# A change to a kernel

A Trainium2 kernel in raw Bass. Each change is traced through the code before it is run; then its result is given, and at the end why.

## The inputs

The reference program's inputs, by name, type and shape:

~~~text
L0_attn_x: float32 [4, 1024, 128]
L0_attn_conv_w: float32 [128, 1, 4]
L0_attn_conv_b: float32 [128]
L0_attn_x_proj_dt_w: float32 [64, 128]
L0_attn_dt_proj_w: float32 [128, 64]
L0_attn_dt_proj_b: float32 [128]
L0_attn_B_proj_w: float32 [16, 128]
L0_attn_C_proj_w: float32 [16, 128]
L0_attn_A_log: float32 [128, 16]
L0_attn_D_param: float32 [128]
L0_ffn_gate_w: float32 [8, 128]
L0_ffn_gate_b: float32 [8]
L0_ffn_w1: float32 [8, 128, 176]
L0_ffn_b1: float32 [8, 176]
L0_ffn_w3: float32 [8, 128, 176]
L0_ffn_b3: float32 [8, 176]
L0_ffn_w2: float32 [8, 176, 128]
L0_ffn_b2: float32 [8, 128]
L0_ffn_sw1: float32 [128, 176]
L0_ffn_sb1: float32 [176]
L0_ffn_sw3: float32 [128, 176]
L0_ffn_sb3: float32 [176]
L0_ffn_sw2: float32 [176, 128]
L0_ffn_sb2: float32 [128]
L0_c: float32 [4, 128]
L0_wmod: float32 [128, 768]
~~~

## The kernel

This version passes the check below. Parts that the changes do not touch are left out, as marked.

~~~python
from contextlib import ExitStack
import concourse.bass as bass
from concourse import mybir
ALU = mybir.AluOpType
ACT = mybir.ActivationFunctionType
AX = mybir.AxisListType
F32 = mybir.dt.float32
BF16 = mybir.dt.bfloat16
U32 = mybir.dt.uint32
F32R = mybir.dt.float32r
HIGH_BITS = 0xFFFFF000
P = 128
CH = 512
SUB = CH // P
NB = 4
L = 1024
NCH = NB * L // CH
NS = 16
TAPS = 4
R = 64
E = 8
H = 176
HR = E * H
HA = HR + H
JR = HR // P
JA = -(-HA // P)
LAST = HA - (JA - 1) * P
EPS = 1e-5
HRING = 4
HP = 3
assert HR % P == 0
def width(j):
    return P if j < JA - 1 else LAST
class Chunk:
    def __init__(self, off, i=None, mult=0):
        self.off, self.i, self.mult = off, i, mult
        self.par = off % 2
    def plus(self, d):
        return Chunk(self.off + d, self.i, self.mult)
    def count(self, per, extra):
        v = self.off * per + extra
        return v if self.i is None else self.i * (self.mult * per) + v
EARLY = 8
SLOT_STATES = {1: 8, 3: 9, 5: 10, 7: 11, 9: 12, 10: 13, 11: 14, 12: 15}
assert EARLY + len(SLOT_STATES) == NS
DECAYS_0, DECAYS_1, DECAYS_2 = 4, 9, 14
AT_HT, AT_CONV, AT_SILU, AT_ENDS, AT_SPLIT, AT_SOFT, AT_MID = 3, 3, 7, 8, 9, 10, 11
ROUTER_STAGES = 14
STEPS = NCH + 2
def ring_order(number):
    scan, experts = number < NCH, number >= 2
    out = [("N", n) for n in range(EARLY)] if scan else []
    for slot in range(1, JA + 1):
        if experts and slot <= JR:
            out.append(("R", slot - 1))
        if scan and slot in SLOT_STATES:
            out.append(("N", SLOT_STATES[slot]))
    return out
def ring_start(number):
    return sum(len(ring_order(n)) for n in range(number))
def adaln_kernel(nc, x, conv_w, conv_b, xdt_w, dt_w, dt_b, b_w, c_w, a_log, d_par, gate_w, gate_b,
# ... lines 62 to 64 left out
    c_dram = nc.dram_tensor("c_scratch", (2, NS, CH), F32).ap()
    with ExitStack() as ctx:
        def sb(name, shape, dt=F32):
            return ctx.enter_context(nc.sbuf_tensor(name, shape, dt))
        def bank(name, dt=F32):
            return ctx.enter_context(nc.psum_tensor(name, [P, CH], dt))
        def sem(name):
            return ctx.enter_context(nc.semaphore(name))
# ... lines 73 to 90 left out
        convw_sb = sb("convw_sb", [P, TAPS])
# ... lines 92 to 113 left out
        x_sb = sb("x_sb", [P, 2, SUB, P])
        stats = sb("stats", [P, 2, SUB, 6])
        mv = sb("mv", [P, 2, SUB, 2])
        ve = sb("ve", [P, 2, SUB])
        half = sb("half", [P, SUB])
        r0 = sb("r0", [P, 2, SUB])
        nt = sb("nt", [P, 2, 2, SUB])
        rstd = sb("rstd", [P, 2, SUB])
        xn = sb("xn", [P, 2, SUB, P])
        h_t = sb("h_t", [P, 2, TAPS - 1 + CH])
        cv = sb("cv", [P, 2, CH])
        e_one, miss = cv[:, 0, :], cv[:, 1, :]
        xc = sb("xc", [P, 2, CH])
        z_abs = sb("z_abs", [P, CH])
        z_pos = sb("z_pos", [P, CH])
# ... lines 129 to 132 left out
        b_split = sb("b_split", [96, 2, CH], BF16)
        b_rest = sb("b_rest", [96, CH])
# ... lines 135 to 145 left out
        x2, o_sb = mix_work[:, 0:2, :], mix_work[:, 2:4, :]
# ... lines 147 to 178 left out
        misc_t = misc[:, :].rearrange("p (s d) -> p s d", s=SUB)
        names = """w_in wr_in w2_in wm_in vz x_in ones_set id_set idb_set selz sel_s selp sel_e iota_set halo_set
        vecT vec_ready projT proj_ready bcw_ready cond_ready condT condt_ready dtT dtt_ready stepw_ps stepw_ready
        mod_ps mod_ready mod_a mod_b mods_ready aexp_ready aneg_ready b2_a b2_b b2_c b2_ready modp_set modm_set modt_set modg_set
        st1 mv1 ve1 r1 nt1 rstd1 xn1 xnT1 ht_ready halo conv_step conv_ready xc_ready zdt_ready zdt_abs zdt_used
        eneg_ready eone_ready lone_ready lzero_ready miss_ready dt_ready u_ready bcp_ready bhi_ready crow_ready
        brest_ready bmid_ready b_ready c_dram_in decay_ready
        bb_ready ub_done scan_done carry_done cmul acc_step acc_ready
        x_used x2_ready x2_done diag_set mods_b st2 mv2 ve2 r2 nt2 rstd2 xn2 xnT2 h2_ready hh_ready h2s_ready whi_ready wsplit_ready half_set base_ready lg_ready nmax_ready ls_ready
        ge_ready gsum_ready grec_ready score_ready biased_ready top_ready topi_ready topf_ready hot_ready hots_ready
        rw_ready rwh_ready rwr_ready rwm_ready r3_ready rwT_ready rwt_ready
        p3_ready u3_done p1_ready z_done s_done rwb_ready hg_done w2_done v2_ready out_ps out_ready
        st_out"""
        S = {n: sem(n) for n in names.split()}
        (w_in, wr_in, w2_in, wm_in, vz, x_in, ones_set, id_set, idb_set, selz, sel_s, selp, sel_e, iota_set,
         halo_set, vecT, vec_ready, projT, proj_ready, bcw_ready, cond_ready, condT, condt_ready, dtT, dtt_ready,
         stepw_ps, stepw_ready, mod_ps, mod_ready, mod_a, mod_b, mods_ready, aexp_ready, aneg_ready, b2_a, b2_b,
         b2_c, b2_ready, modp_set, modm_set, modt_set, modg_set, st1, mv1, ve1, r1, nt1, rstd1, xn1, xnT1, ht_ready, halo, conv_step,
         conv_ready, xc_ready, zdt_ready, zdt_abs, zdt_used, eneg_ready, eone_ready, lone_ready, lzero_ready, miss_ready,
         dt_ready, u_ready, bcp_ready, bhi_ready, crow_ready, brest_ready, bmid_ready, b_ready,
         c_dram_in, decay_ready, bb_ready, ub_done, scan_done, carry_done, cmul, acc_step, acc_ready,
         x_used, x2_ready, x2_done, diag_set, mods_b, st2, mv2, ve2, r2, nt2, rstd2, xn2, xnT2, h2_ready, hh_ready, h2s_ready, whi_ready, wsplit_ready, half_set, base_ready, lg_ready, nmax_ready,
         ls_ready, ge_ready, gsum_ready, grec_ready, score_ready, biased_ready, top_ready, topi_ready, topf_ready,
         hot_ready, hots_ready, rw_ready, rwh_ready, rwr_ready, rwm_ready, r3_ready, rwT_ready, rwt_ready,
         p3_ready, u3_done, p1_ready, z_done, s_done, rwb_ready, hg_done, w2_done, v2_ready, out_ps,
# ... lines 204 to 206 left out
        def alone(eng):
            eng.nop(nofuse=True)
        def run(eng, step):
            step(0, Chunk(0))
            step(1, Chunk(1))
            with eng.Fori(0, (NCH - 4) // 2) as i:
                step(2, Chunk(2, i, 2))
                step(3, Chunk(3, i, 2))
            for number in range(NCH - 2, STEPS):
                step(number, Chunk(number))
        def stages(number):
            return number < NCH - 1, number < NCH, 1 <= number <= NCH, number >= 2
        @block.sync
        def _(sp):
            def rows(dst, src, s):
                sp.dma_start(dst, src).then_inc(s, 16)
            def one(v):
                return v.rearrange("(a n) -> a n", a=1)
# ... lines 225 to 270 left out
            def step(number, c):
                prep, scan, head, experts = stages(number)
                if prep:
                    load_x(c.plus(1))
                    save_c(c.plus(1))
                    for g in range(4):
                        spread_c(c.plus(1), g)
                if experts:
                    store(c.plus(-2))
            run(sp, step)
        @block.gpsimd
        def _(pool):
# ... lines 283 to 304 left out
            flat = sel_expert[:, :, :].rearrange("r j m -> r (j m)")
            pool.tensor_tensor(flat, sel_part[:, 0, :], sel_part[:, 1, :], ALU.add).then_inc(sel_e, 1)
            pool.wait_ge(sel_e, 1)
            pool.tensor_tensor(flat, flat, sel_part[:, 2, :], ALU.add).then_inc(sel_e, 1)
            pool.memset(half[:, :], -0.5).then_inc(half_set, 1)
            pool.iota(iota_f[:, :], [[1, E]], base=0, channel_multiplier=0,
                      allow_small_or_imprecise_dtypes=True).then_inc(iota_set, 1)
            def state(k, n):
                if n == 1 and (k.i is not None or k.off):
                    pool.wait_ge(acc_step, k.count(NS - 1, 0))
                pool.wait_ge(scan_done, k.count(NS, n + 1))
                if n % 4 == 0:
                    pool.wait_ge(c_in[n // 4], k.count(16, 16))
                h = h_s[:, n % HRING, :]
                if k.par == 0:
                    alone(pool)
                    pool.tensor_copy(carry[:, n:n + 1], h[:, CH - 1:CH]).then_inc(carry_done, 1)
                dst = acc[:, k.par, :] if n == 0 else hc[:, n % 2, :]
                if n >= 3:
                    pool.wait_ge(acc_step, k.count(NS - 1, n - 2))
                pool.tensor_tensor(dst, h, c_all[:, n, :], ALU.mult).then_inc(cmul, 1)
            def add(k, n):
                pool.wait_ge(cmul, k.count(NS, n + 1))
                if n >= 2:
                    pool.wait_ge(acc_step, k.count(NS - 1, n - 1))
                a = acc[:, k.par, :]
                pool.tensor_tensor(a, a, hc[:, n % 2, :], ALU.add).then_inc(acc_step, 1)
            def rsqrt_start(k, which, ve_sem, r_sem):
                pool.wait_ge(ve_sem, k.count(1, 1))
                pool.tensor_tensor(r0[:, which, :], ve[:, which, :], half[:, :], ALU.pow).then_inc(r_sem, 1)
            pool.wait_ge(half_set, 1)
            rsqrt_start(Chunk(0), 0, ve1, r1)
            def step(number, c):
                prep, scan, head, experts = stages(number)
                for n in range(NS):
                    if scan:
                        state(c, n)
                        if n >= 2:
                            add(c, n - 1)
                    if n == 1 and head:
                        rsqrt_start(c.plus(-1), 1, ve2, r2)
                    if n == 3 and prep:
                        rsqrt_start(c.plus(1), 0, ve1, r1)
                if scan:
                    add(c, NS - 1)
            run(pool, step)
        @block.scalar
        def _(act):
# ... lines 353 to 357 left out
            act.dma_start(dt_rows[:, :], dt_w).then_inc(wm_in, 16)
            act.dma_start(convw_sb[:, :], conv_w.rearrange("d a t -> d (a t)")).then_inc(wm_in, 16)
            act.dma_start(alog_sb[:, :], a_log).then_inc(wm_in, 16)
            act.dma_start(gateb_sb[:, :], gate_b.rearrange("(a n) -> a n", a=1).broadcast_to([P, E]))\
# ... lines 362 to 367 left out
            act.activation(a_exp[:, :], alog_sb[:, :], ACT.Exp).then_inc(aexp_ready, 1)
            def load_table(func):
                return act.activation(probe[:, :], some, func)
            def modulate_prep(k):
                act.wait_ge(xnT1, k.count(1, 1))
                act.wait_ge(modp_set, (k.off // 2 + 1) if k.i is None else k.i + k.off // 2 + 1)
                act.activation(h_t[:, k.par, TAPS - 1:], misc[:, :], ACT.Identity, bias=mod_prep[:, 0:1],
                               scale=mod_prep[:, 1:2]).then_inc(ht_ready, 1)
            def conv_silu(k):
                act.wait_ge(conv_ready, k.count(1, 1))
                act.activation(xc[:, k.par, :], cv[:, 1, :], ACT.Silu, bias=vec[:, CONVB:CONVB + 1])\
                   .then_inc(xc_ready, 1)
            def softplus_ends(k):
                bias = vec[:, DTB:DTB + 1]
                act.wait_ge(zdt_ready, k.count(1, 1))
                act.activation(z_abs[:, :], misc[:, :], ACT.Abs, bias=bias).then_inc(zdt_abs, 1)
                act.activation(z_pos[:, :], misc[:, :], ACT.Relu, bias=bias).then_inc(zdt_used, 1)
            def softplus(k):
                act.wait_ge(zdt_abs, k.count(1, 1))
                act.activation(e_neg[:, :], z_abs[:, :], ACT.Exp, scale=-1.0).then_inc(eneg_ready, 1)
                act.wait_ge(eneg_ready, k.count(1, 1))
                act.activation(e_one, e_neg[:, :], ACT.Identity, bias=1.0).then_inc(eone_ready, 1)
                act.wait_ge(eone_ready, k.count(1, 1))
                act.activation(l_one[:, :], e_one, ACT.Ln).then_inc(lone_ready, 1)
            def split_high(k):
                act.wait_ge(bcp_ready, k.count(1, 1))
                act.activation(b_split[:, k.par, :], misc[0:96, :], ACT.Copy).then_inc(bhi_ready, 1)
                act.activation(c_rows[:, :], misc[0:32, :], ACT.Copy).then_inc(crow_ready, 1)
            def split_mid(k):
                act.wait_ge(brest_ready, k.count(1, 1))
                for lo, hi in ((32, 64), (64, 96)):
                    act.activation(b_split[lo:hi, k.par, :], b_rest[lo:hi, :], ACT.Copy).then_inc(bmid_ready, 1)
            def decays(k, first, end):
                if first == 0:
                    act.wait_ge(dt_ready, k.count(1, 1))
                    if k.i is None and k.off == 0:
                        act.wait_ge(mod_ps, 1)
                        act.wait_ge(sel_e, 2)
                for n in range(first, end):
                    if k.i is not None or k.off:
                        act.wait_ge(scan_done, k.count(NS, n + 1 - NS))
                    act.activation(decay[:, n, :], dt_sb[:, :], ACT.Exp, scale=a_neg[:, n:n + 1])\
                       .then_inc(decay_ready, 1)
            def u3_tile(k, j):
                m = width(j)
                act.wait_ge(p3_ready, k.count(JA, j + 1))
                if j >= 2:
                    act.wait_ge(z_done, k.count(JA, j - 1))
                act.activation(u3[0:m, j % 2, :], p3_bank[0:m, :], ACT.Identity, bias=vec[0:m, B3 + j:B3 + j + 1])\
                   .then_inc(u3_done, 1)
# ... lines 418 to 428 left out
            act.wait_ge(aneg_ready, 1)
            some = vec[:, 0:1]
            act.wait_ge(vec_ready, 1)
            modulate_prep(Chunk(0))
            conv_silu(Chunk(0))
            softplus_ends(Chunk(0))
            split_high(Chunk(0))
            split_mid(Chunk(0))
            softplus(Chunk(0))
            def step(number, c):
# ... lines 439 to 443 left out
                    u3_tile(f, 1)
                if head:
                    act.wait_ge(x2_ready, g.count(1, 1))
                    act.wait_ge(st2, g.count(1, 1))
                    act.activation(x2[:, g.par, :], misc[:, :], ACT.Copy).then_inc(x2_done, 1)
                if scan:
                    decays(c, DECAYS_1, DECAYS_2)
                if head:
                    act.wait_ge(modm_set, (g.off // 2 + 1) if g.i is None else g.i + g.off // 2 + 1)
                    act.wait_ge(xnT2, g.count(1, 1))
                    act.activation(h2_t[:, :], misc[:, :], ACT.Identity, bias=mod_head[:, 0:1],
                                   scale=mod_head[:, 1:2]).then_inc(h2_ready, 1)
                if scan:
                    decays(c, DECAYS_2, NS)
                load_table(ACT.Silu)
                for slot in range(1, JA + 1):
                    if experts:
# ... lines 461 to 463 left out
                    if prep:
                        if slot == AT_HT:
                            modulate_prep(p)
                        if slot == AT_SILU:
                            conv_silu(p)
                        if slot == AT_ENDS:
                            softplus_ends(p)
                        if slot == AT_SPLIT:
                            split_high(p)
                    if slot == AT_SOFT and head:
                        act.wait_ge(ls_ready, g.count(1, 1))
                        act.activation(ge[:, :, :], ls[:, :, :], ACT.Exp).then_inc(ge_ready, 1)
                    if slot == AT_SOFT and prep:
# ... lines 477 to 481 left out
                if experts:
                    act.wait_ge(w2_done, f.count(JA, JA))
                    act.activation(v2, y_bank[:, :], ACT.Identity, bias=mod_tail[:, 1:2],
                                   scale=mod_tail[:, 0:1]).then_inc(v2_ready, 1)
                if head:
                    u3_tile(g, 0)
# ... lines 488 to 501 left out
        def _(pe):
# ... lines 503 to 523 left out
            def tok_to_feat(src):
                for s in range(SUB):
                    mm = pe.transpose(misc[:, s * P:(s + 1) * P], src[:, s, :], ident[:, :])
                return mm
            def add_transposed(src, diag, last):
                for s in range(SUB):
                    mm = pe.matmul(misc[:, s * P:(s + 1) * P], src[:, s * P:(s + 1) * P], diag,
                                   start=False, stop=last and s == SUB - 1)
                return mm
            def step_sizes(k):
                pe.wait_ge(xc_ready, k.count(1, 1))
                pe.wait_ge(ht_ready, k.count(1, 1))
                pe.matmul(misc[:, :], step_w[:, :], xc[:, k.par, :], start=True, stop=True).then_inc(zdt_ready, 1)
# ... lines 537 to 556 left out
            def step(number, c):
# ... lines 558 to 572 left out
                def state(n):
                    if not scan:
                        return
                    to = ring("N", n)
                    pe.matmul(to[:, :], sel_state[:, n, :], b_split[:, c.par, :], start=True, stop=True)\
                      .then_inc(bb_ready, 1)
                def weight(j):
                    pe.matmul(ring("R", j)[:, :], sel_expert[:, j, :], rw_t[:, f.par, :], start=True, stop=True)\
                      .then_inc(rwb_ready, 1)
# ... lines 582 to 602 left out
                if head:
                    pe.wait_ge(diag_set, (g.off // 2 + 1) if g.i is None else g.i + g.off // 2 + 1)
                    pe.wait_ge(out_ready, f.count(1, 1) if number > 1 else 1)
                    pe.matmul(misc[:, :], ident[:, :], x_sb[:, g.par, :, :].rearrange("p s d -> p (s d)"),
                              start=True, stop=False).then_inc(x_used, 1)
                    add_transposed(xc[:, g.par, :], gate_diag[:, 1, :], False)
                state(3)
                if experts:
                    experts_in(f, 1)
                if head:
                    pe.wait_ge(acc_step, g.count(NS - 1, NS - 1))
                    add_transposed(acc[:, g.par, :], gate_diag[:, 0, :], True).then_inc(x2_ready, 1)
                state(4)
                state(5)
                if head:
                    pe.wait_ge(xn2, g.count(1, 1))
                    pe.wait_ge(x2_done, g.count(1, 1))
                    tok_to_feat(xn[:, 1, :, :]).then_inc(xnT2, 1)
                for n in range(6, EARLY):
                    state(n)
                if head:
                    pe.wait_ge(h2_ready, g.count(1, 1))
                    for s in range(SUB):
                        mm = pe.matmul(misc[:, s * E:(s + 1) * E], h2_t[:, s * P:(s + 1) * P],
                                       proj_t[:, 2 * NS:2 * NS + E], start=True, stop=True)
                    mm.then_inc(lg_ready, 1)
                for slot in range(1, JA + 1):
                    if experts:
# ... lines 631 to 690 left out
        def _(dve):
# ... lines 692 to 729 left out
            dve.tensor_scalar(mods[:, :, 7], mods[:, :, 6], vec[:, SB2:SB2 + 1], None, ALU.mult)\
               .then_inc(mods_ready, 1)
            dve.tensor_scalar(mods[:, :, 3], mods[:, :, 2], vec[:, DPAR:DPAR + 1], None, ALU.mult).then_inc(mods_b, 1)
            dve.wait_ge(mods_ready, 1)
            dve.wait_ge(mods_b, 1)
            dve.tensor_copy(mod_prep[:, :], mods[:, 0, 0:2]).then_inc(modp_set, 1)
            dve.wait_ge(wm_in, 16 * 13)
            dve.tensor_copy(b2_part[:, 0, :], b2_rows[:, :]).then_inc(b2_a, 1)
            dve.wait_ge(b2_a, 1)
            dve.tensor_tensor(b2_rest[:, :], b2_rows[:, :], b2_part[:, 0, :], ALU.subtract).then_inc(b2_b, 1)
            dve.wait_ge(b2_b, 1)
            dve.tensor_copy(b2_part[:, 1, :], b2_rest[:, :]).then_inc(b2_c, 1)
            dve.wait_ge(b2_c, 1)
            dve.tensor_tensor(b2_part[:, 2, :], b2_rest[:, :], b2_part[:, 1, :], ALU.subtract).then_inc(b2_ready, 1)
            dve.wait_ge(iota_set, 1)
            def moments(k, which, src, s_stats, s_mv, s_ve):
                for s in range(SUB):
                    st = dve.bn_stats(stats[:, which, s, :], src[:, s, :])
                st.then_inc(s_stats, 1)
                dve.wait_ge(s_stats, k.count(1, 1))
                alone(dve)
                for s in range(SUB):
                    ag = dve.bn_aggr(mv[:, which, s, :], stats[:, which, s, :])
                ag.then_inc(s_mv, 1)
                dve.wait_ge(s_mv, k.count(1, 1))
                dve.tensor_scalar(ve[:, which, :], mv[:, which, :, 1], EPS, None, ALU.add).then_inc(s_ve, 1)
            def normalise(k, which, src, s_r, s_nt, s_rstd, s_xn):
                dve.wait_ge(s_r, k.count(1, 1))
                t = nt[:, which, :, :]
                dve.tensor_tensor(t[:, 0, :], r0[:, which, :], r0[:, which, :], ALU.mult).then_inc(s_nt, 1)
                dve.wait_ge(s_nt, k.count(2, 1))
                dve.scalar_tensor_tensor(t[:, 1, :], t[:, 0, :], -0.5, ve[:, which, :], ALU.mult, ALU.mult)\
                   .then_inc(s_nt, 1)
                dve.wait_ge(s_nt, k.count(2, 2))
                dve.scalar_tensor_tensor(rstd[:, which, :], t[:, 1, :], 1.5, r0[:, which, :], ALU.add, ALU.mult)\
                   .then_inc(s_rstd, 1)
                dve.wait_ge(s_rstd, k.count(1, 1))
                for s in range(SUB):
                    ts = dve.tensor_scalar(xn[:, which, s, :], src[:, s, :], mv[:, which, s, 0:1],
                                           rstd[:, which, s:s + 1], ALU.subtract, ALU.mult)
                ts.then_inc(s_xn, 1)
            def prep_moments(k):
                dve.wait_ge(x_in, k.count(16, 16))
                moments(k, 0, x_sb[:, k.par, :, :], st1, mv1, ve1)
            def prep_normalise(k):
                normalise(k, 0, x_sb[:, k.par, :, :], r1, nt1, rstd1, xn1)
            def convolve(k, t):
                h = h_t[:, k.par, :]
                if t == 0:
                    dve.wait_ge(ht_ready, k.count(1, 1))
                    if k.par == 1:
                        dve.tensor_copy(h[:, 0:TAPS - 1], h_t[:, 0, CH:CH + TAPS - 1]).then_inc(halo, 1)
                        dve.wait_ge(halo, (k.off // 2 + 1) if k.i is None else k.i + k.off // 2 + 1)
                    dve.tensor_scalar(cv[:, 0, :], h[:, 0:CH], convw_sb[:, 0:1], None, ALU.mult)\
                       .then_inc(conv_step, 1)
                else:
                    dve.wait_ge(conv_step, k.count(3, t))
                    dve.scalar_tensor_tensor(cv[:, t % 2, :], h[:, t:t + CH], convw_sb[:, t:t + 1],
                                             cv[:, (t - 1) % 2, :], ALU.mult, ALU.add)\
                       .then_inc(conv_step if t < TAPS - 1 else conv_ready, 1)
            def step_miss(k):
                dve.wait_ge(eone_ready, k.count(1, 1))
                dve.scalar_tensor_tensor(miss, e_one, 1.0, e_neg[:, :], ALU.subtract, ALU.subtract)\
                   .then_inc(miss_ready, 1)
            def step_base(k):
                dve.wait_ge(miss_ready, k.count(1, 1))
                dve.tensor_tensor(z_pos[:, :], z_pos[:, :], miss, ALU.subtract).then_inc(base_ready, 1)
            def step_size(k):
                dve.wait_ge(lone_ready, k.count(1, 1))
                dve.scalar_tensor_tensor(l_one[:, :], e_one, 1.0, l_one[:, :], ALU.is_gt, ALU.mult)\
                   .then_inc(lzero_ready, 1)
                dve.wait_ge(base_ready, k.count(1, 1))
                if k.i is not None or k.off:
                    dve.wait_ge(decay_ready, k.count(NS, 0))
                dve.wait_ge(lzero_ready, k.count(1, 1))
                dve.tensor_tensor(dt_sb[:, :], l_one[:, :], z_pos[:, :], ALU.add).then_inc(dt_ready, 1)
            def scan_input(k):
                dve.wait_ge(dt_ready, k.count(1, 1))
                dve.tensor_tensor(u_sb[:, k.par, :], dt_sb[:, :], xc[:, k.par, :], ALU.mult).then_inc(u_ready, 1)
            def b_remainder(k):
                dve.wait_ge(bhi_ready, k.count(1, 1))
                dve.wait_ge(crow_ready, k.count(1, 1))
                dve.tensor_tensor(b_rest[:, :], misc[0:96, :], b_split[:, k.par, :], ALU.subtract)\
                   .then_inc(brest_ready, 1)
            def b_low(k):
                dve.wait_ge(bmid_ready, k.count(2, 2))
                low = b_split[64:96, k.par, :]
                dve.tensor_tensor(low, b_rest[64:96, :], low, ALU.subtract).then_inc(b_ready, 1)
            prep_moments(Chunk(0))
            prep_normalise(Chunk(0))
            for t in range(TAPS):
                convolve(Chunk(0), t)
            b_remainder(Chunk(0))
            b_low(Chunk(0))
            step_miss(Chunk(0))
            step_base(Chunk(0))
            step_size(Chunk(0))
            scan_input(Chunk(0))
            def step(number, c):
# ... lines 829 to 832 left out
                def spread(kind, n):
                    return bc_bank[(start + order.index((kind, n))) % 2]
                def scan_state(n):
                    if not scan:
                        return
                    dve.wait_ge(ub_done, c.count(NS, n + 1))
                    dve.wait_ge(decay_ready, c.count(NS, n + 1))
                    if n >= HRING or number:
                        dve.wait_ge(cmul, c.count(NS, n - HRING + 1))
                    first = 0.0
                    if c.par == 1:
                        dve.wait_ge(carry_done, (c.off // 2 * NS + n + 1) if c.i is None
                                    else c.i * NS + (c.off // 2 * NS + n + 1))
                        first = carry[:, n:n + 1]
                    dve.tensor_tensor_scan(h_s[:, n % HRING, :], decay[:, n, :], in_bank[n % 2][:, :],
                                           first, ALU.mult, ALU.add).then_inc(scan_done, 1)
                def state_input(n):
                    if not scan:
                        return
                    if n == 0:
                        dve.wait_ge(u_ready, c.count(1, 1))
                    dve.wait_ge(bb_ready, c.count(NS, n + 1))
                    if n >= 2 or number:
                        dve.wait_ge(scan_done, c.count(NS, n - 1))
                    dve.tensor_tensor(in_bank[n % 2][:, :], u_sb[:, c.par, :], spread("N", n)[:, :], ALU.mult)\
                       .then_inc(ub_done, 1)
                def hidden(j):
                    if not experts:
                        return
                    m = width(j)
                    dve.wait_ge(u3_done, f.count(JA, j + 1))
                    dve.wait_ge(p1_ready, f.count(JA, j + 1))
                    if j >= 2:
                        dve.wait_ge(s_done, f.count(JA, j - 1))
                    dve.scalar_tensor_tensor(z_sb[0:m, j % 2, :], p1_bank[0:m, :],
                                             vec[0:m, B1 + j:B1 + j + 1], u3[0:m, j % 2, :],
                                             ALU.add, ALU.mult).then_inc(z_done, 1)
# ... lines 870 to 941 left out
                if number % 2 == 1:
                    if head:
                        b = g.off // 2 if g.i is None else g.i + g.off // 2
                        dve.tensor_copy(mod_gate[:, :], mods[:, b, 2:4]).then_inc(modg_set, 1)
                        dve.wait_ge(modg_set, (g.off // 2 + 1) if g.i is None else g.i + g.off // 2 + 1)
                        dve.tensor_scalar(gate_diag[:, 0, :], ident[:, :], mod_gate[:, 0:1], None, ALU.mult)
                        dve.tensor_scalar(gate_diag[:, 1, :], ident[:, :], mod_gate[:, 1:2], None, ALU.mult)\
                           .then_inc(diag_set, 1)
                    if prep:
                        b = p.off // 2 if p.i is None else p.i + p.off // 2
                        dve.tensor_copy(mod_prep[:, :], mods[:, b, 0:2]).then_inc(modp_set, 1)
                state_input(0)
                state_input(1)
# ... lines 955 to 957 left out
                scan_state(1)
                state_input(3)
                scan_state(2)
                if head:
                    dve.wait_ge(x2_ready, g.count(1, 1))
                    moments(g, 1, misc_t, st2, mv2, ve2)
                    if number % 2 == 1:
                        b = g.off // 2 if g.i is None else g.i + g.off // 2
                        dve.tensor_copy(mod_head[:, :], mods[:, b, 4:6]).then_inc(modm_set, 1)
                    elif experts:
                        b = f.off // 2 if f.i is None else f.i + f.off // 2
                        dve.tensor_copy(mod_tail[:, :], mods[:, b, 6:8]).then_inc(modt_set, 1)
                state_input(4)
                scan_state(3)
                if head:
                    dve.wait_ge(x2_done, g.count(1, 1))
                    normalise(g, 1, x2[:, g.par, :].rearrange("p (s d) -> p s d", s=SUB), r2, nt2, rstd2, xn2)
                hidden(1)
                state_input(5)
                if prep:
                    prep_moments(p)
                scan_state(4)
                for n in range(6, EARLY):
                    state_input(n)
                    scan_state(n - 1)
                if prep:
                    prep_normalise(p)
                scan_state(EARLY - 1)
                if head:
                    dve.wait_ge(h2_ready, g.count(1, 1))
                    dve.tensor_scalar(h2_m.bitcast(U32), h2_t[:, :].bitcast(U32), HIGH_BITS, None,
                                      ALU.bitwise_and).then_inc(hh_ready, 1)
                    logits = misc[:, 0:SUB * E].rearrange("p (s e) -> p s e", s=SUB)
                    dve.wait_ge(lg_ready, g.count(1, 1))
                    dve.tensor_reduce(nmax[:, :], logits, AX.X, ALU.max, negate=True).then_inc(nmax_ready, 1)
                    dve.wait_ge(hh_ready, g.count(1, 1))
                    dve.tensor_copy(h2_hi[:, g.par, :], h2_m)
                    dve.tensor_tensor(h2_lo[:, g.par, :], h2_t[:, :], h2_m, ALU.subtract)\
                       .then_inc(h2s_ready, 1)
                    dve.wait_ge(nmax_ready, g.count(1, 1))
                    dve.tensor_tensor(ls[:, :, :], logits, nmax[:, :].unsqueeze(2).broadcast_to([P, SUB, E]),
                                      ALU.add).then_inc(ls_ready, 1)
                if number == 0:
                    dve.wait_ge(w_in, 16 * 4)
# ... lines 1002 to 1010 left out
                for slot in range(1, JA + 1):
# ... lines 1012 to 1023 left out
                        pending = SLOT_STATES[slot]
                        state_input(pending)
                    if prep:
                        if AT_CONV <= slot < AT_CONV + TAPS:
                            convolve(p, slot - AT_CONV)
                        if slot == AT_SOFT:
                            b_remainder(p)
                            step_miss(p)
                            step_base(p)
                        if slot == AT_SOFT + 1:
                            step_size(p)
                            scan_input(p)
                        if slot == AT_MID + 1:
                            b_low(p)
                for stage in range(3 * (JA + 1 - AT_SOFT) - 1, ROUTER_STAGES):
                    router(stage)
            run(dve, step)
_INS = ['L0_attn_x', 'L0_attn_conv_w', 'L0_attn_conv_b', 'L0_attn_x_proj_dt_w', 'L0_attn_dt_proj_w',
# ... lines 1042 to 1045 left out
_OUTS = [((4, 1024, 128), 'float32')]
def kernel(**inputs):
# ... lines 1048 to 1053 left out
    for name in _INS:
        a = _np.ascontiguousarray(inputs[name])
        arrays[f"in_{name}_dram"] = a
        args.append(nc.dram_tensor(f"in_{name}_dram", a.shape, _mybir.dt.from_np(a.dtype), kind="ExternalInput").ap())
    for i, (shape, dtype) in enumerate(_OUTS):
        dt = _mybir.dt.from_np(_np.dtype(dtype))
        args.append(nc.dram_tensor(f"out_{i}_dram", shape, dt, kind="ExternalOutput").ap())
# ... lines 1061 to 1065 left out
~~~

## The check

Each version is built for the chip and then run in the instruction-level simulator with its race detector on. The run must end, and the outputs must be finite and agree with the reference within bounds. A version can fail by a data race, a semaphore race, a deadlock, NaN or inf, wrong values, a read of memory that it has not written, or a refusal by the build. The simulator fills memory that was never written with NaN and refuses most reads of bytes that still belong to an earlier tile. The race detector takes semaphore waits and drains, with what follows from them, as order. Queue order serves between TensorE's matmuls and transposes, except in the row-tile case below; on another engine it does not order a compute instruction's write after an earlier compute instruction's read, whatever the distance. It also counts as data races, when nothing orders them, two engines on one PSUM bank and 32-partition quadrant, reads included; two matmuls from different row tiles of one tiling mode into one bank and quadrant; and two Pool instructions in which different Q7 cores both read or both write the same 16 partitions, the cores being counted from each operand's start partition. A wait on an engine's compute instruction covers its earlier compute instructions. Most reads of SBUF or PSUM bytes last written under another tensor's name are refused, padding included.

## Change 1, to the kernel above

~~~diff
--- before.py
+++ after.py
@@ -43,8 +43,9 @@
 EARLY = 8
 SLOT_STATES = {1: 8, 3: 9, 5: 10, 7: 11, 9: 12, 10: 13, 11: 14, 12: 15}
 assert EARLY + len(SLOT_STATES) == NS
-DECAYS_0, DECAYS_1, DECAYS_2 = 4, 9, 14
+DECAYS_0, DECAYS_1, DECAYS_2, DECAYS_3 = 4, 9, 12, 14
 AT_HT, AT_CONV, AT_SILU, AT_ENDS, AT_SPLIT, AT_SOFT, AT_MID = 3, 3, 7, 8, 9, 10, 11
+POOL_BASE = 11
 ROUTER_STAGES = 14
 STEPS = NCH + 2
 def ring_order(number):
@@ -115,10 +116,11 @@
         stats = sb("stats", [P, 2, SUB, 6])
         mv = sb("mv", [P, 2, SUB, 2])
         ve = sb("ve", [P, 2, SUB])
-        half = sb("half", [P, SUB])
+        half = sb("half", [P, 2, SUB])
         r0 = sb("r0", [P, 2, SUB])
         nt = sb("nt", [P, 2, 2, SUB])
         rstd = sb("rstd", [P, 2, SUB])
+        shift = sb("shift", [P, 2, SUB])
         xn = sb("xn", [P, 2, SUB, P])
         h_t = sb("h_t", [P, 2, TAPS - 1 + CH])
         cv = sb("cv", [P, 2, CH])
@@ -180,11 +182,11 @@
         names = """w_in wr_in w2_in wm_in vz x_in ones_set id_set idb_set selz sel_s selp sel_e iota_set halo_set
         vecT vec_ready projT proj_ready bcw_ready cond_ready condT condt_ready dtT dtt_ready stepw_ps stepw_ready
         mod_ps mod_ready mod_a mod_b mods_ready aexp_ready aneg_ready b2_a b2_b b2_c b2_ready modp_set modm_set modt_set modg_set
-        st1 mv1 ve1 r1 nt1 rstd1 xn1 xnT1 ht_ready halo conv_step conv_ready xc_ready zdt_ready zdt_abs zdt_used
+        st_done mv_done ve_done r_done nt_step rstd_done xn1 xnT1 tap0_ready ht_ready halo conv_step conv_ready xc_ready zdt_ready zdt_abs zdt_used
         eneg_ready eone_ready lone_ready lzero_ready miss_ready dt_ready u_ready bcp_ready bhi_ready crow_ready
         brest_ready bmid_ready b_ready c_dram_in decay_ready
         bb_ready ub_done scan_done carry_done cmul acc_step acc_ready
-        x_used x2_ready x2_done diag_set mods_b st2 mv2 ve2 r2 nt2 rstd2 xn2 xnT2 h2_ready hh_ready h2s_ready whi_ready wsplit_ready half_set base_ready lg_ready nmax_ready ls_ready
+        x_used x2_ready x2_done diag_set mods_b xn2 xnT2 h2_ready hh_ready h2s_ready whi_ready wsplit_ready half_set base_ready lg_ready nmax_ready ls_ready
         ge_ready gsum_ready grec_ready score_ready biased_ready top_ready topi_ready topf_ready hot_ready hots_ready
         rw_ready rwh_ready rwr_ready rwm_ready r3_ready rwT_ready rwt_ready
         p3_ready u3_done p1_ready z_done s_done rwb_ready hg_done w2_done v2_ready out_ps out_ready
@@ -193,11 +195,11 @@
         (w_in, wr_in, w2_in, wm_in, vz, x_in, ones_set, id_set, idb_set, selz, sel_s, selp, sel_e, iota_set,
          halo_set, vecT, vec_ready, projT, proj_ready, bcw_ready, cond_ready, condT, condt_ready, dtT, dtt_ready,
          stepw_ps, stepw_ready, mod_ps, mod_ready, mod_a, mod_b, mods_ready, aexp_ready, aneg_ready, b2_a, b2_b,
-         b2_c, b2_ready, modp_set, modm_set, modt_set, modg_set, st1, mv1, ve1, r1, nt1, rstd1, xn1, xnT1, ht_ready, halo, conv_step,
+         b2_c, b2_ready, modp_set, modm_set, modt_set, modg_set, st_done, mv_done, ve_done, r_done, nt_step, rstd_done, xn1, xnT1, tap0_ready, ht_ready, halo, conv_step,
          conv_ready, xc_ready, zdt_ready, zdt_abs, zdt_used, eneg_ready, eone_ready, lone_ready, lzero_ready, miss_ready,
          dt_ready, u_ready, bcp_ready, bhi_ready, crow_ready, brest_ready, bmid_ready, b_ready,
          c_dram_in, decay_ready, bb_ready, ub_done, scan_done, carry_done, cmul, acc_step, acc_ready,
-         x_used, x2_ready, x2_done, diag_set, mods_b, st2, mv2, ve2, r2, nt2, rstd2, xn2, xnT2, h2_ready, hh_ready, h2s_ready, whi_ready, wsplit_ready, half_set, base_ready, lg_ready, nmax_ready,
+         x_used, x2_ready, x2_done, diag_set, mods_b, xn2, xnT2, h2_ready, hh_ready, h2s_ready, whi_ready, wsplit_ready, half_set, base_ready, lg_ready, nmax_ready,
          ls_ready, ge_ready, gsum_ready, grec_ready, score_ready, biased_ready, top_ready, topi_ready, topf_ready,
          hot_ready, hots_ready, rw_ready, rwh_ready, rwr_ready, rwm_ready, r3_ready, rwT_ready, rwt_ready,
          p3_ready, u3_done, p1_ready, z_done, s_done, rwb_ready, hg_done, w2_done, v2_ready, out_ps,
@@ -306,7 +308,7 @@
             pool.tensor_tensor(flat, sel_part[:, 0, :], sel_part[:, 1, :], ALU.add).then_inc(sel_e, 1)
             pool.wait_ge(sel_e, 1)
             pool.tensor_tensor(flat, flat, sel_part[:, 2, :], ALU.add).then_inc(sel_e, 1)
-            pool.memset(half[:, :], -0.5).then_inc(half_set, 1)
+            pool.memset(half[:, :, :], -0.5).then_inc(half_set, 1)
             pool.iota(iota_f[:, :], [[1, E]], base=0, channel_multiplier=0,
                       allow_small_or_imprecise_dtypes=True).then_inc(iota_set, 1)
             def state(k, n):
@@ -329,22 +331,26 @@
                     pool.wait_ge(acc_step, k.count(NS - 1, n - 1))
                 a = acc[:, k.par, :]
                 pool.tensor_tensor(a, a, hc[:, n % 2, :], ALU.add).then_inc(acc_step, 1)
-            def rsqrt_start(k, which, ve_sem, r_sem):
-                pool.wait_ge(ve_sem, k.count(1, 1))
-                pool.tensor_tensor(r0[:, which, :], ve[:, which, :], half[:, :], ALU.pow).then_inc(r_sem, 1)
+            def rsqrt_start(steps, lo, hi):
+                pool.wait_ge(ve_done, steps)
+                pool.tensor_tensor(r0[:, lo:hi, :], ve[:, lo:hi, :], half[:, lo:hi, :], ALU.pow).then_inc(r_done, 1)
+            def step_base(k):
+                pool.wait_ge(miss_ready, k.count(1, 1))
+                pool.tensor_tensor(z_pos[:, :], z_pos[:, :], miss, ALU.subtract).then_inc(base_ready, 1)
             pool.wait_ge(half_set, 1)
-            rsqrt_start(Chunk(0), 0, ve1, r1)
+            rsqrt_start(1, 0, 1)
+            step_base(Chunk(0))
             def step(number, c):
                 prep, scan, head, experts = stages(number)
-                for n in range(NS):
+                for n in range(NS if prep or head else 0):
                     if scan:
                         state(c, n)
                         if n >= 2:
                             add(c, n - 1)
-                    if n == 1 and head:
-                        rsqrt_start(c.plus(-1), 1, ve2, r2)
-                    if n == 3 and prep:
-                        rsqrt_start(c.plus(1), 0, ve1, r1)
+                    if n == 2:
+                        rsqrt_start(c.count(1, 2), 0 if prep else 1, 2 if head else 1)
+                    if n == POOL_BASE and prep:
+                        step_base(c.plus(1))
                 if scan:
                     add(c, NS - 1)
             run(pool, step)
@@ -368,7 +374,21 @@
             act.activation(a_exp[:, :], alog_sb[:, :], ACT.Exp).then_inc(aexp_ready, 1)
             def load_table(func):
                 return act.activation(probe[:, :], some, func)
+            def normalise(which, src, steps, done):
+                act.wait_ge(rstd_done, steps)
+                for s in range(SUB):
+                    ac = act.activation(xn[:, which, s, :], src[:, s, :], ACT.Identity,
+                                        bias=shift[:, which, s:s + 1], scale=rstd[:, which, s:s + 1])
+                ac.then_inc(done, 1)
+            def first_tap(k):
+                h = h_t[:, k.par, :]
+                act.wait_ge(ht_ready, k.count(1, 1))
+                if k.par == 1:
+                    act.wait_ge(halo, (k.off // 2 + 1) if k.i is None else k.i + k.off // 2 + 1)
+                act.activation(cv[:, 0, :], h[:, 0:CH], ACT.Identity, scale=convw_sb[:, 0:1]).then_inc(tap0_ready, 1)
             def modulate_prep(k):
+                if k.par == 1:
+                    act.activation(h_t[:, 1, 0:TAPS - 1], h_t[:, 0, CH:CH + TAPS - 1], ACT.Copy).then_inc(halo, 1)
                 act.wait_ge(xnT1, k.count(1, 1))
                 act.wait_ge(modp_set, (k.off // 2 + 1) if k.i is None else k.i + k.off // 2 + 1)
                 act.activation(h_t[:, k.par, TAPS - 1:], misc[:, :], ACT.Identity, bias=mod_prep[:, 0:1],
@@ -429,7 +449,9 @@
             act.wait_ge(aneg_ready, 1)
             some = vec[:, 0:1]
             act.wait_ge(vec_ready, 1)
+            normalise(0, x_sb[:, 0, :, :], 2, xn1)
             modulate_prep(Chunk(0))
+            first_tap(Chunk(0))
             conv_silu(Chunk(0))
             softplus_ends(Chunk(0))
             split_high(Chunk(0))
@@ -444,17 +466,24 @@
                     u3_tile(f, 1)
                 if head:
                     act.wait_ge(x2_ready, g.count(1, 1))
-                    act.wait_ge(st2, g.count(1, 1))
+                    act.wait_ge(st_done, c.count(1, 2))
                     act.activation(x2[:, g.par, :], misc[:, :], ACT.Copy).then_inc(x2_done, 1)
                 if scan:
                     decays(c, DECAYS_1, DECAYS_2)
+                if head:
+                    act.wait_ge(x2_done, g.count(1, 1))
+                    normalise(1, x2[:, g.par, :].rearrange("p (s d) -> p s d", s=SUB), c.count(2, 4), xn2)
+                if scan:
+                    decays(c, DECAYS_2, DECAYS_3)
+                if prep:
+                    normalise(0, x_sb[:, p.par, :, :], c.count(2, 4), xn1)
                 if head:
                     act.wait_ge(modm_set, (g.off // 2 + 1) if g.i is None else g.i + g.off // 2 + 1)
                     act.wait_ge(xnT2, g.count(1, 1))
                     act.activation(h2_t[:, :], misc[:, :], ACT.Identity, bias=mod_head[:, 0:1],
                                    scale=mod_head[:, 1:2]).then_inc(h2_ready, 1)
                 if scan:
-                    decays(c, DECAYS_2, NS)
+                    decays(c, DECAYS_3, NS)
                 load_table(ACT.Silu)
                 for slot in range(1, JA + 1):
                     if experts:
@@ -464,6 +493,7 @@
                     if prep:
                         if slot == AT_HT:
                             modulate_prep(p)
+                            first_tap(p)
                         if slot == AT_SILU:
                             conv_silu(p)
                         if slot == AT_ENDS:
@@ -614,12 +644,12 @@
                     add_transposed(acc[:, g.par, :], gate_diag[:, 0, :], True).then_inc(x2_ready, 1)
                 state(4)
                 state(5)
+                for n in range(6, EARLY):
+                    state(n)
                 if head:
                     pe.wait_ge(xn2, g.count(1, 1))
                     pe.wait_ge(x2_done, g.count(1, 1))
                     tok_to_feat(xn[:, 1, :, :]).then_inc(xnT2, 1)
-                for n in range(6, EARLY):
-                    state(n)
                 if head:
                     pe.wait_ge(h2_ready, g.count(1, 1))
                     for s in range(SUB):
@@ -742,58 +772,48 @@
             dve.wait_ge(b2_c, 1)
             dve.tensor_tensor(b2_part[:, 2, :], b2_rest[:, :], b2_part[:, 1, :], ALU.subtract).then_inc(b2_ready, 1)
             dve.wait_ge(iota_set, 1)
-            def moments(k, which, src, s_stats, s_mv, s_ve):
+            def moments_start(which, src):
                 for s in range(SUB):
                     st = dve.bn_stats(stats[:, which, s, :], src[:, s, :])
-                st.then_inc(s_stats, 1)
-                dve.wait_ge(s_stats, k.count(1, 1))
+                return st
+            def moments_end(steps, lo, hi):
+                dve.wait_ge(st_done, steps)
                 alone(dve)
-                for s in range(SUB):
-                    ag = dve.bn_aggr(mv[:, which, s, :], stats[:, which, s, :])
-                ag.then_inc(s_mv, 1)
-                dve.wait_ge(s_mv, k.count(1, 1))
-                dve.tensor_scalar(ve[:, which, :], mv[:, which, :, 1], EPS, None, ALU.add).then_inc(s_ve, 1)
-            def normalise(k, which, src, s_r, s_nt, s_rstd, s_xn):
-                dve.wait_ge(s_r, k.count(1, 1))
-                t = nt[:, which, :, :]
-                dve.tensor_tensor(t[:, 0, :], r0[:, which, :], r0[:, which, :], ALU.mult).then_inc(s_nt, 1)
-                dve.wait_ge(s_nt, k.count(2, 1))
-                dve.scalar_tensor_tensor(t[:, 1, :], t[:, 0, :], -0.5, ve[:, which, :], ALU.mult, ALU.mult)\
-                   .then_inc(s_nt, 1)
-                dve.wait_ge(s_nt, k.count(2, 2))
-                dve.scalar_tensor_tensor(rstd[:, which, :], t[:, 1, :], 1.5, r0[:, which, :], ALU.add, ALU.mult)\
-                   .then_inc(s_rstd, 1)
-                dve.wait_ge(s_rstd, k.count(1, 1))
-                for s in range(SUB):
-                    ts = dve.tensor_scalar(xn[:, which, s, :], src[:, s, :], mv[:, which, s, 0:1],
-                                           rstd[:, which, s:s + 1], ALU.subtract, ALU.mult)
-                ts.then_inc(s_xn, 1)
-            def prep_moments(k):
-                dve.wait_ge(x_in, k.count(16, 16))
-                moments(k, 0, x_sb[:, k.par, :, :], st1, mv1, ve1)
-            def prep_normalise(k):
-                normalise(k, 0, x_sb[:, k.par, :, :], r1, nt1, rstd1, xn1)
+                for which in range(lo, hi):
+                    for s in range(SUB):
+                        ag = dve.bn_aggr(mv[:, which, s, :], stats[:, which, s, :])
+                ag.then_inc(mv_done, 1)
+            def variance(steps, lo, hi):
+                dve.wait_ge(mv_done, steps)
+                dve.tensor_scalar(ve[:, lo:hi, :], mv[:, lo:hi, :, 1], EPS, None, ALU.add).then_inc(ve_done, 1)
+            def newton_1(steps, lo, hi):
+                dve.wait_ge(r_done, steps)
+                dve.tensor_tensor(nt[:, lo:hi, 0, :], r0[:, lo:hi, :], r0[:, lo:hi, :], ALU.mult).then_inc(nt_step, 1)
+            def newton_2(steps, lo, hi):
+                dve.wait_ge(nt_step, 2 * steps - 1)
+                dve.scalar_tensor_tensor(nt[:, lo:hi, 1, :], nt[:, lo:hi, 0, :], -0.5, ve[:, lo:hi, :],
+                                         ALU.mult, ALU.mult).then_inc(nt_step, 1)
+            def newton_3(steps, lo, hi):
+                dve.wait_ge(nt_step, 2 * steps)
+                dve.scalar_tensor_tensor(rstd[:, lo:hi, :], nt[:, lo:hi, 1, :], 1.5, r0[:, lo:hi, :],
+                                         ALU.add, ALU.mult).then_inc(rstd_done, 1)
+            def shifts(steps, lo, hi):
+                dve.wait_ge(rstd_done, 2 * steps - 1)
+                dve.scalar_tensor_tensor(shift[:, lo:hi, :], mv[:, lo:hi, :, 0], -1.0, rstd[:, lo:hi, :],
+                                         ALU.mult, ALU.mult).then_inc(rstd_done, 1)
             def convolve(k, t):
                 h = h_t[:, k.par, :]
-                if t == 0:
-                    dve.wait_ge(ht_ready, k.count(1, 1))
-                    if k.par == 1:
-                        dve.tensor_copy(h[:, 0:TAPS - 1], h_t[:, 0, CH:CH + TAPS - 1]).then_inc(halo, 1)
-                        dve.wait_ge(halo, (k.off // 2 + 1) if k.i is None else k.i + k.off // 2 + 1)
-                    dve.tensor_scalar(cv[:, 0, :], h[:, 0:CH], convw_sb[:, 0:1], None, ALU.mult)\
-                       .then_inc(conv_step, 1)
+                if t == 1:
+                    dve.wait_ge(tap0_ready, k.count(1, 1))
                 else:
-                    dve.wait_ge(conv_step, k.count(3, t))
-                    dve.scalar_tensor_tensor(cv[:, t % 2, :], h[:, t:t + CH], convw_sb[:, t:t + 1],
-                                             cv[:, (t - 1) % 2, :], ALU.mult, ALU.add)\
-                       .then_inc(conv_step if t < TAPS - 1 else conv_ready, 1)
+                    dve.wait_ge(conv_step, k.count(2, t - 1))
+                dve.scalar_tensor_tensor(cv[:, t % 2, :], h[:, t:t + CH], convw_sb[:, t:t + 1],
+                                         cv[:, (t - 1) % 2, :], ALU.mult, ALU.add)\
+                   .then_inc(conv_step if t < TAPS - 1 else conv_ready, 1)
             def step_miss(k):
                 dve.wait_ge(eone_ready, k.count(1, 1))
                 dve.scalar_tensor_tensor(miss, e_one, 1.0, e_neg[:, :], ALU.subtract, ALU.subtract)\
                    .then_inc(miss_ready, 1)
-            def step_base(k):
-                dve.wait_ge(miss_ready, k.count(1, 1))
-                dve.tensor_tensor(z_pos[:, :], z_pos[:, :], miss, ALU.subtract).then_inc(base_ready, 1)
             def step_size(k):
                 dve.wait_ge(lone_ready, k.count(1, 1))
                 dve.scalar_tensor_tensor(l_one[:, :], e_one, 1.0, l_one[:, :], ALU.is_gt, ALU.mult)\
@@ -815,14 +835,15 @@
                 dve.wait_ge(bmid_ready, k.count(2, 2))
                 low = b_split[64:96, k.par, :]
                 dve.tensor_tensor(low, b_rest[64:96, :], low, ALU.subtract).then_inc(b_ready, 1)
-            prep_moments(Chunk(0))
-            prep_normalise(Chunk(0))
-            for t in range(TAPS):
+            dve.wait_ge(x_in, 16)
+            moments_start(0, x_sb[:, 0, :, :]).then_inc(st_done, 1)
+            for part in (moments_end, variance, newton_1, newton_2, newton_3, shifts):
+                part(1, 0, 1)
+            for t in range(1, TAPS):
                 convolve(Chunk(0), t)
             b_remainder(Chunk(0))
             b_low(Chunk(0))
             step_miss(Chunk(0))
-            step_base(Chunk(0))
             step_size(Chunk(0))
             scan_input(Chunk(0))
             def step(number, c):
@@ -958,9 +979,18 @@
                 scan_state(1)
                 state_input(3)
                 scan_state(2)
+                lo, hi = 0 if prep else 1, 2 if head else 1
+                normed = prep or head
+                if prep:
+                    dve.wait_ge(x_in, p.count(16, 16))
+                    st = moments_start(0, x_sb[:, p.par, :, :])
                 if head:
                     dve.wait_ge(x2_ready, g.count(1, 1))
-                    moments(g, 1, misc_t, st2, mv2, ve2)
+                    st = moments_start(1, misc_t)
+                if normed:
+                    st.then_inc(st_done, 1)
+                steps = c.count(1, 2)
+                if head:
                     if number % 2 == 1:
                         b = g.off // 2 if g.i is None else g.i + g.off // 2
                         dve.tensor_copy(mod_head[:, :], mods[:, b, 4:6]).then_inc(modm_set, 1)
@@ -968,21 +998,27 @@
                         b = f.off // 2 if f.i is None else f.i + f.off // 2
                         dve.tensor_copy(mod_tail[:, :], mods[:, b, 6:8]).then_inc(modt_set, 1)
                 state_input(4)
+                if normed:
+                    moments_end(steps, lo, hi)
                 scan_state(3)
-                if head:
-                    dve.wait_ge(x2_done, g.count(1, 1))
-                    normalise(g, 1, x2[:, g.par, :].rearrange("p (s d) -> p s d", s=SUB), r2, nt2, rstd2, xn2)
+                if normed:
+                    variance(steps, lo, hi)
                 hidden(1)
                 state_input(5)
-                if prep:
-                    prep_moments(p)
                 scan_state(4)
-                for n in range(6, EARLY):
-                    state_input(n)
-                    scan_state(n - 1)
-                if prep:
-                    prep_normalise(p)
-                scan_state(EARLY - 1)
+                if normed:
+                    newton_1(steps, lo, hi)
+                state_input(6)
+                if normed:
+                    newton_2(steps, lo, hi)
+                scan_state(5)
+                if normed:
+                    newton_3(steps, lo, hi)
+                state_input(7)
+                if normed:
+                    shifts(steps, lo, hi)
+                scan_state(6)
+                scan_state(7)
                 if head:
                     dve.wait_ge(h2_ready, g.count(1, 1))
                     dve.tensor_scalar(h2_m.bitcast(U32), h2_t[:, :].bitcast(U32), HIGH_BITS, None,
@@ -1024,17 +1060,16 @@
                         pending = SLOT_STATES[slot]
                         state_input(pending)
                     if prep:
-                        if AT_CONV <= slot < AT_CONV + TAPS:
+                        if slot == AT_MID + 1:
+                            b_low(p)
+                        if AT_CONV < slot < AT_CONV + TAPS:
                             convolve(p, slot - AT_CONV)
                         if slot == AT_SOFT:
                             b_remainder(p)
                             step_miss(p)
-                            step_base(p)
                         if slot == AT_SOFT + 1:
                             step_size(p)
                             scan_input(p)
-                        if slot == AT_MID + 1:
-                            b_low(p)
                 for stage in range(3 * (JA + 1 - AT_SOFT) - 1, ROUTER_STAGES):
                     router(stage)
             run(dve, step)
~~~

### Trace

1. The hunks, in order.
- Constants: `DECAYS_3` is added with `DECAYS_2` now 12, and `POOL_BASE = 11`.
- SBUF: `half` becomes `[P, 2, SUB]` and `shift` is new.
- Semaphores: twelve (`st1`..`rstd2`) give way to `st_done mv_done ve_done r_done nt_step rstd_done`, plus `tap0_ready`.
- Pool: one `rsqrt_start` per step at n == 2, and `step_base` arrives. The loop is empty when neither prep nor head holds.
- Scalar: gains `normalise`, `first_tap` and the halo copy. Decays are re-split.
- TensorE: states 6 and 7 move ahead of the `xn2` wait.
- Vector: both layer norms are joined over `lo:hi` and interleaved with the scan. Convolution loses tap 0, `step_base` leaves, and `b_low` moves within the slot body.

2. Names. Both lists place `tap0_ready` between `xnT1` and `ht_ready`, and both drop the second six after `mods_b`. The orders agree. SBUF growth is 16 + 32 bytes per partition.

3. Counts. The prologue increments each joint semaphore to steps = 1. Step number uses `c.count(1, 2)`: step 0 gives 2, step 4 (i=1, off=2) gives 2+4 = 6, step 8 gives 10. Increments occur in steps 0 to 8, since prep or head holds there; step 9 has neither, and Pool's range is 0. `nt_step` rises by two: waits of 2·steps−1 and 2·steps are 3 and 4 in step 0. `rstd_done` also rises by two; Scalar waits `c.count(2, 4)`, which is 4 in step 0, 12 in step 4, 20 in step 8, always 2·steps. Each semaphore has one incrementing engine, so no wait can be met by a rival engine.

4. Does `2 * steps - 1` work on a loop expression? `c.i * NS + (...)` shows products with the integer on the right; an integer on the left is not shown. Behaviour of the builder is unseen, so this remains a small open risk.

5. Is there a cycle among Vector, Pool, Scalar and TensorE in step 1 or a middle step? Vector runs scan 2, waits `x_in`, waits `x2_ready`, then input 4, aggregation, scan 3, `variance`, `hidden(1)`, input 5, scan 4, `newton_1`. Pool reaches n == 2 after state(2), which needs `scan_done` for n = 2, already issued. `ve_done` follows scan 3, whose `cmul` wait is `count(NS, 0)`, all of the previous step. Scan 4 needs this step's cmul 1, and Pool issued state(0) before blocking. `newton_1` then gets `r_done`. Scans 6 and 7 need cmul 3 and 4, which come after Pool is free. No cycle there.

6. Scalar's decays. Scan 4 needs decay index 4, issued after the x2 copy, whose waits `x2_ready` and `st_done` are met earlier on Vector. Indices to 8 come before `normalise(1, ...)`. `shifts` sits after scan 5, so decays to index 5 suffice. Scans 6 and 7 need indices 6 and 7, also below 9. Closed.

7. TensorE. Input 6 and input 7 now precede `shifts`, so the `xn2` wait ahead of `state(6)` would have closed a cycle; the hunk moves both states up. The body of `ring` is left out; `spread` alternates two banks, so state 6 can depend on input 4 and state 7 on input 5, both earlier on Vector. The order of N entries is unchanged.

8. The earlier `x_in` wait. `load_x` is left out. The buffer it reuses held chunk g, read by the matmul that increments `x_used`; that matmul precedes `x2_ready` on TensorE and its own waits are `diag_set` and `out_ready`. The next Vector wait is `x2_ready` anyway. Printed lines show no loop.

9. Pool's `step_base` at n == 11: `miss_ready` comes in Vector slot 10. The most demanding scan, n = 15, needs `cmul` 12, and Pool has issued state(11), the twelfth, before blocking. `step_size` in slot 11 waits `base_ready`; Pool needs scan 11 to get there, and its input is in slot 7. The line that runs the pending scan is left out, but it cannot follow input 13 in slot 10, since `state_input` waits `scan_done` n−1 = 12. No deadlock on the visible lines. In the prologue the chain Scalar, `step_miss`, Pool, `step_size` is acyclic.

10. Bytes of `step_base`. `z_pos` is written by Scalar before `eone_ready`; Vector waits that before `miss_ready`, and Pool waits the latter. The next Scalar write of `z_pos` follows a `dt_ready` wait in `decays(…first == 0)`, and `dt_ready` follows `base_ready`. `miss` is `cv[:, 1, :]`; Vector's tap 1 overwrites it only after having waited `base_ready`. Pool operands are SBUF, full partitions.

11. `first_tap` writes `cv[:, 0, :]`, also `e_one`. Its old readers are `step_miss` and the `is_gt` instruction; the latter's `lzero_ready` is waited before the instruction carrying `dt_ready`, which Scalar waits. Taps: t=1 waits `tap0_ready`; t=2 overwrites slot 0 after `conv_step` count(2, 1), finishing t=1's read; t=3 waits count(2, 2). Two increments per chunk match. Scalar writes `e_one` only after `conv_ready`.

12. Halo copy on Scalar. Its source `h_t[:, 0, 512:515]` is finished by the `ht_ready` wait in the previous `first_tap`. The old readers of `h_t[:, 1, 0:3]` finished before `conv_ready`, waited in `conv_silu`. Chunk 3 at i=0 waits halo 2, its second increment. The next overwrite of the source is after `first_tap` waited `halo`. For chunk 0 the zero halo's writer is left out; if it is an earlier Pool or Vector instruction, `rstd_done` covers it through `r_done`.

13. Removed waits. Vector no longer waits `ht_ready` before rewriting `mod_prep`; `tap0_ready` comes from Scalar after its own `ht_ready` wait. Vector no longer waits `x2_done` there; `h2_ready` follows it on Scalar. `convw_sb`, now read by Scalar, is ordered by Vector's `wm_in` 208 wait, then `rstd_done`.

14. Small tiles. Can `bn_aggr` overwrite `mv` while `shifts` still reads it? Vector does not wait 2·steps itself, but Scalar does before `tap0_ready` (steps 0 to 6) or `h2_ready` (steps 1 to 8), both waited by Vector before the next aggregation. The same chain protects `rstd` and `shift`. `ve` is freed by `r_done` and `nt_step`, `r0` by Pool's `ve_done` wait, `stats` by `mv_done`, `nt` by `nt_step` and `rstd_done`.

15. `xn` and `misc`. Scalar rewrites `xn[:, 0]` after waiting the prior `xnT1`, and `xn[:, 1]` after `xnT2`. `x_sb` is loaded before Scalar's read through `x_in`, and reused only after TensorE saw `xn1`. In `misc`, Scalar's copy waits `st_done`, which sits on the last `bn_stats` of the PSUM source, so the two readers never meet in the bank. TensorE's next write waits `x2_done` and `xn2`.

16. Operands and values. `[P,1]` bias and scale in an Identity ACTIVATE fit the form func(scale·in + bias) that the Trainium skill gives under "ScalarE: Activation LUTs". x·rstd − mean·rstd equals the old form up to rounding. `nt[:, lo:hi, 0, :]` and `mv[:, lo:hi, :, 0]` are both [P, n, 4]. With lo=1 in steps 7 and 8 and hi=1 in step 0, only initialised halves are read.

17. Weighing. No fault stands on printed lines. The riskiest new access is Vector's reuse of `mv` and `rstd` without a direct wait, closed by `act.wait_ge(rstd_done, steps)` followed by `tap0_ready` or `h2_ready`. Remaining risk lies in left-out loads and in the left-hand multiply. A pass is forecast.

Verdict before the run: it passes the check (chance of passing: 84 in 100).

### Result

The version passed the check.

## Why change 1 passed

A near version failed with a data race:

~~~text
RaceCondition: Serialization hazard (Pool instruction with Q7 core 0 reading SBUF partitions 64-79 then Pool instruction with Q7 core 4 reading SBUF partitions 64-79): the earlier instruction is Pool instruction #26 and engine Pool is only synchronized with Pool instructions through #25 when the current instruction issues; two Q7 cores both reading, or both writing, the same 16 SBUF partitions at the same time can corrupt data and hang the Pool engine (seen on trn2 hardware). Make the Pool engine wait for the earlier instruction's completion before it issues the current one.
Earlier instruction:
[cut]
~~~

From that version to this one (the hunks that bear on the fault; one other is left out):

~~~diff
--- before.py
+++ after.py
@@ -338,11 +338,6 @@
                 pool.wait_ge(miss_ready, k.count(1, 1))
                 pool.tensor_tensor(z_pos[:, :], z_pos[:, :], miss, ALU.subtract).then_inc(base_ready, 1)
-            def b_low(k):
-                pool.wait_ge(bmid_ready, k.count(2, 2))
-                low = b_split[64:96, k.par, :]
-                pool.tensor_tensor(low, b_rest[64:96, :], low, ALU.subtract).then_inc(b_ready, 1)
             pool.wait_ge(half_set, 1)
             rsqrt_start(1, 0, 1)
-            b_low(Chunk(0))
             step_base(Chunk(0))
             def step(number, c):
@@ -357,6 +352,4 @@
                     if n == POOL_BASE and prep:
                         step_base(c.plus(1))
-                    if n == POOL_BASE + 1 and prep:
-                        b_low(c.plus(1))
                 if scan:
                     add(c, NS - 1)
@@ -839,4 +832,8 @@
                 dve.tensor_tensor(b_rest[:, :], misc[0:96, :], b_split[:, k.par, :], ALU.subtract)\
                    .then_inc(brest_ready, 1)
+            def b_low(k):
+                dve.wait_ge(bmid_ready, k.count(2, 2))
+                low = b_split[64:96, k.par, :]
+                dve.tensor_tensor(low, b_rest[64:96, :], low, ALU.subtract).then_inc(b_ready, 1)
             dve.wait_ge(x_in, 16)
             moments_start(0, x_sb[:, 0, :, :]).then_inc(st_done, 1)
@@ -846,4 +843,5 @@
                 convolve(Chunk(0), t)
             b_remainder(Chunk(0))
+            b_low(Chunk(0))
             step_miss(Chunk(0))
             step_size(Chunk(0))
@@ -1063,4 +1061,6 @@
                         state_input(pending)
                     if prep:
+                        if slot == AT_MID + 1:
+                            b_low(p)
                         if AT_CONV < slot < AT_CONV + TAPS:
                             convolve(p, slot - AT_CONV)
~~~

The easiest break was the Pool queue, which gains work here. The rule comes from the check and the message: two Pool instructions in which different Q7 cores read, or write, the same 16 partitions need a completion wait between them. The Trainium skill's GPSIMD page supports the base fact: consecutive Pool instructions are no barrier between cores.

In the near version `pool.tensor_tensor(low, b_rest[64:96, :], low, ALU.subtract)` starts at partition 64, so core 0 reads 64-79. The prologue then ran `step_base(Chunk(0))`, whose operands start at partition 0, so core 4 reads 64-79. Between them stood only `pool.wait_ge(miss_ready, k.count(1, 1))`. Vector's `step_miss` raises that semaphore without depending on `b_low`. Likely #26 is that `b_low` and the current instruction is `step_base`; the message prints neither name.

Here `dve.tensor_tensor(low, b_rest[64:96, :], low, ALU.subtract)` keeps the offset subtraction on Vector. What moved to Pool, `pool.tensor_tensor(z_pos[:, :], z_pos[:, :], miss, ALU.subtract)`, spans all partitions from 0, as do `rsqrt_start`, which was on Pool before, and the printed `state` and `add` instructions. Each core keeps its own 16 partitions.

The trace in hindsight. The forecast was right. Step 10 came nearest the decisive point with "full partitions", but never named the Q7 core rule; step 17 ranked another access as riskiest.

Step 5 is false in "cmul 3 and 4, which come after Pool is free": cmul 3 comes from state(2), issued before `rsqrt_start`; only 4 comes after. Step 6 is false in "decay index 4, issued after the x2 copy": the batch after the copy starts at `DECAYS_1` = 9; indices below 9 must precede it, in left-out lines. Neither slip creates a cycle. Step 11's list of old readers of `e_one` leaves out Scalar's own `act.activation(l_one[:, :], e_one, ACT.Ln)`; it is covered, since Vector waits `lone_ready` before the `is_gt` instruction, and Scalar later waits `dt_ready`.

Steps 8, 9, 12 and 15 leaned on left-out lines: `load_x`, the pending scan, the zero halo's writer, the reuse of `x_sb`. The pass settles those and step 4's `2 * steps - 1` for the simulator; chip behaviour is not run.

To carry over. When elementwise work moves to Pool, compare each operand's start partition with its Pool neighbours': if different Q7 cores would read, or write, the same 16 partitions, require a wait that covers the earlier instruction's completion, since a wait on an unrelated Vector result gives none.
